# A change to a kernel

A Trainium2 kernel in raw Bass. Each change is traced through the code before it is run; then its result is given, and at the end why.

## The inputs

From the reference program:

~~~python
kernel_name = 'mk_adaln_d1_jaxref_r4_c7d84d'
~~~

The reference program's inputs, by name, type and shape:

~~~text
L0_attn_x: float32 [2, 2048, 256]
L0_attn_Wqkv: float32 [256, 256]
L0_attn_temp: float32 [16, 1]
L0_attn_Wout: float32 [256, 256]
L0_attn_bout: float32 [256]
L0_ffn_g1: float32 [256]
L0_ffn_g2: float32 [256]
L0_ffn_Wq: float32 [256, 256]
L0_ffn_Wkc: float32 [64, 256]
L0_ffn_Wvc: float32 [64, 256]
L0_ffn_Wo: float32 [256, 256]
L0_ffn_Wr: float32 [8, 256]
L0_ffn_expert_bias: float32 [8]
L0_ffn_sW1: float32 [256, 256]
L0_ffn_sW2: float32 [256, 256]
L0_ffn_sW3: float32 [256, 256]
L0_ffn_eW1: float32 [8, 256, 256]
L0_ffn_eW2: float32 [8, 256, 256]
L0_ffn_eW3: float32 [8, 256, 256]
L0_c: float32 [2, 256]
L0_wmod: float32 [256, 1536]
~~~

## The kernel

This version passes the check below. Parts that the changes do not touch are left out, as marked.

~~~python
from contextlib import ExitStack
import concourse.bass as bass
from concourse import mybir
ALU = mybir.AluOpType
ACT = mybir.ActivationFunctionType
F32 = mybir.dt.float32
F32R = mybir.dt.float32r
I32 = mybir.dt.int32
AX = mybir.AxisListType.X
P = 128
D = 256
NB = 2
NT = 16
S = 2048
NE = 8
EPS_LN = 1e-5
EPS_RMS = 1e-6
NNX = 3
NSX = 3
NXN = 3
NTI = 39
NSTEP = 32
NGS = 8 * NSTEP
# ... lines 24 to 67 left out
READERS = {
    "mod_cols": "v", "mod_rows": "v", "turn": "aa", "project": "va", "logits": "a", "turn_logits": "v",
    "turn_pi": "aa", "oproj": "v", "nx_turn": "a", "k_mm": "v", "v_mm": "v", "q_mm": "a", "max_mm": "v",
    "max_turn": "v", "z_mm": "v", "proj": "v", "rl_turn": "a", "rl_mm": "v", "count": "v",
}
class Banks:
    def __init__(self):
        self.n, self.turn, self.count = 0, 0, {"a": 0, "v": 0}
        self.bank, self.pe, self.out, self.prev, self.held = {}, {}, {}, {}, {}
    def add(self, job, ring):
        for k, reader in enumerate(READERS.get(job[0], "")):
# ... lines 79 to 86 left out
def spread(todo, a, b):
    return [(a + (b - a) * i / len(todo), j) for i, j in enumerate(todo)]
def staged(n, names, *args):
    k = len(names)
    return [(name, *args, i - s) for i in range(n + k - 1) for s, name in enumerate(names) if 0 <= i - s < n]
def pairs(todo, n):
    return [tuple(todo[i:i + n]) for i in range(0, len(todo), n)]
def max_jobs(bh, half):
    return ([("max_mm", bh, half, i, c) for i in range(8) for c in range(4)]
            + [("max_row", bh, half), ("rest",), ("rest",), ("max_turn", bh, half)])
def q_jobs(b, pair):
# ... lines 98 to 103 stand in the diff
    return staged(NT, ("rl_scale", "rl_turn", "rl_mm"), b)
def route_jobs(b, n):
    return pairs([("choose", b)] * 20, n) + pairs([("count", b)] + [("place", b)] * 24, n)
def scatter_jobs(b):
    return [("scatter", b, i) for i in range(NT)]
def split_jobs(ex):
    return [("split_up", ex, 0), ("split_up", ex, 1), ("split_down", ex)]
def combine_jobs(b):
    return [tuple(([("gather", b * NT + i)] if i < NT else [])
                  + ([("finish", b * NT + i - NG + 1)] if i >= NG - 1 else [])) for i in range(NT + NG - 1)]
def flat(todo):
    return [x for j in todo for x in (j if isinstance(j[0], tuple) else [j])] if todo else []
def loop_order():
    slots = {(gs, part): [] for gs in range(NGS) for part in range(4)}
    later = max_jobs(0, 1)
    for bh in range(8):
        todo = spread(later, 0, 41)
        if bh < 7:
# ... lines 122 to 130 stand in the diff
        if bh == 1:
            todo += spread(nx[:NT], 44, 92)
        if bh == 2:
            todo += spread(nx[NT:], 2, 50) + spread([("k_mm", 1, c) for c in range(4)], 54, 92)
        if bh == 3:
            todo += spread([("v_mm", 1, c) for c in range(4)], 20, 80)
        if bh == 4:
            todo += spread(norm_jobs(0), 62, 92)
        rl = rlog_jobs(0)
        if bh == 5:
            todo += spread(rl[:18], 30, 92)
        if bh == 6:
            todo += [(30, ("load_w", NE)), (30, ("load_w", 0))] + spread(rl[18:42], 4, 92)
        if bh == 7:
            todo += spread(rl[42:], 4, 16) + spread(route_jobs(0, 2), 18, 60) + spread(scatter_jobs(0), 60, 92)
            todo += spread(split_jobs(NE), 4, 40)
        todo = sorted(todo, key=lambda x: x[0])
        for i in range(NSTEP):
            gs = bh * NSTEP + i
            for part in range(3):
                if part == 0 and gs + 1 < NGS and i == NSTEP - 1:
                    slots[gs, 3] += [j for _, j in todo]
                    todo = []
                while todo and todo[0][0] <= 3 * i + part:
                    slots[gs, part].append(todo.pop(0)[1])
    return {k: flat(v) for k, v in slots.items()}
TILES = ([(None, i) for i in range(NT)] + [(0, i) for i in range(NTI)] + [(1, i) for i in range(NTI)]
         + [(None, NT + i) for i in range(NT)])
# ... lines 159 to 168 stand in the diff
    order, todo = {}, []
    for s in range(-2, NTL + 2):
        todo += [(n, list(made)) for at, n, made in side if at == s]
        order[s] = []
        for n, left in todo:
            for _ in range(min(int(n * (s + 1)) - int(n * s), len(left))):
                order[s].append(left.pop(0))
    order[NTL + 2] = [j for _, left in todo for j in left]
# ... lines 177 to 180 left out
    def wait_ge(self, sem, value):
        if self.had.get(sem.num, 0) < value:
            self.engine.wait_ge(sem, value)
            self.had[sem.num] = value
def run(work, todo):
    for name, *args in todo:
# ... lines 187 to 191 left out
def _build(nc, ctx, I, out):
    named = {}
    def sem(name):
        if name not in named:
            named[name] = ctx.enter_context(nc.semaphore(name))
        return named[name]
    def sb(name, shape, dt=F32, c=None):
        return (c or ctx).enter_context(nc.sbuf_tensor(name, shape, dt))
    PS = ctx.enter_context(nc.psum_tensor("PS", [P, 8, 512], F32))
    ident = sb("ident", [P, P])
    X2 = sb("X2", [P, NB * NT, D])
    gb = sb("gb", [P, NB, D])
    g1c = sb("g1c", [P, 2])
    g2c = sb("g2c", [P, 2])
    eps = sb("eps", [P, 2])
    ssq2 = sb("ssq2", [P, NB * NT])
# ... lines 208 to 213 stand in the diff
    pri = sb("pri", [P, NE])
    thr = sb("thr", [1, NTI])
    wr = sb("wr", [P, 2, NE])
    r_l = sb("r_l", [P, NT, NE])
    r_q = sb("r_q", [P, NT, NE])
    r_M = sb("r_M", [P, NE, NT])
    r_c = r_q[:, :, :].rearrange("p t e -> p (t e)").rearrange("p (e t) -> p e t", e=NE)
    r_e = sb("r_e", [P, 6, NE])
    r_i = sb("r_i", [P, NE], I32)
    with ExitStack() as c:
        qst = sb("qst", [P, 512], c=c)
    r_t = sb("r_t", [1, NTI, NE])
    r_v = sb("r_v", [1, NTI])
    rm = sb("rm", [P, 8, NT])
    oh1 = sb("oh1", [P, NT, NE])
    oh2 = sb("oh2", [P, NT, NE])
# ... lines 230 to 257 left out
    c3 = ExitStack()
    V = sb("V", [P, NB * NT, 2, 64], F32R, c=c3)
    mx = sb("mx", [P, 2, 8, 4], c=c3)
    m16 = sb("m16", [P, 2, 8], c=c3)
    mT = sb("mT", [8, 2, P], F32R, c=c3)
    rz = sb("rz", [P, 2, 8], c=c3)
    ones = sb("ones", [P, 1], c=c3)
    wk = sb("wk", [P, 2, P], c=c3)
    wv = sb("wv", [P, 2, 64], c=c3)
    wqp = sb("wqp", [P, 2, D], c=c3)
# ... lines 268 to 287 left out
    LB = sb("LB", [P, 2, NB, 16], c=c1)
# ... lines 289 to 299 left out
    piE = X2[:, NT:NT + 8, :].rearrange("p (r t) d -> p r t d", r=2)
    piT = X2[:, NT + 8:2 * NT, :].rearrange("p a d -> p (a d)").rearrange("p (r c n) -> p r c n", r=2, c=2)
    junk = sb("junk", [P, 512], c=c1)
    wmod = W[1][:, :, :, :].rearrange("p a c n -> p (a c n)")[:, 0:12 * D].rearrange("p (c n) -> p c n", c=2)
    c1.close()
    QA2 = sb("QA2", [P, S], F32R, c=c3)
# ... lines 306 to 315 stand in the diff
    QB = [Q01[2][:, :], Q01[3][:, :], QB2[:, :]]
    KA, KB = [KA0[:, :], KA1[:, :]], [KB0[:, :], KB1[:, :]]
    qaf = [q.bitcast(F32) for q in QA]
    vf = V[:, :, :, :].bitcast(F32)
    phf = PH[:, :, :].bitcast(F32)
    c3.close()
    wh = sb("wh", [P, NE, 2, 768], F32R)
    wl = sb("wl", [P, NE, 2, 768], F32R)
# ... lines 324 to 333 left out
    banks = Banks()
    for job in FRONT:
        banks.add(job, [0, 1, 2, 3, 4, 5, 6, 7])
    front = dict(banks.count, pe=banks.n)
    for gs in range(NGS):
        for part in (3, 0, 1, 2):
            for job in LOOP[gs, part]:
                banks.add(job, [6, 7])
    loop = dict(banks.count, pe=banks.n)
    banks.turn = 0
    for s in range(-2, NTL + 3):
        for job in TAIL[s]:
            banks.add(job, [2, 7])
    def out_of(w, key):
        reader, value = banks.out[key]
        w.wait_ge(sem("act_out" if reader == "a" else "dve_out"), value)
    def pe_of(w, key):
        w.wait_ge(sem("pe_use"), banks.pe[key])
    def front_done(w):
        w.wait_ge(sem("pe_use"), front["pe"])
        w.wait_ge(sem("act_out"), front["a"])
        w.wait_ge(sem("dve_out"), front["v"])
        w.wait_ge(sem("h2"), 8)
        w.wait_ge(sem("x2"), 8)
        w.wait_ge(sem("ql"), 8)
        w.wait_ge(sem("qd"), 8)
        w.wait_ge(sem("kb"), 4)
        w.wait_ge(sem("xp"), 8)
        w.wait_ge(sem("dotg"), 16)
        w.wait_ge(sem("d_spill0"), 16)
        w.wait_ge(sem("d_spill1"), 16)
    def attention_done(w):
        pe_of(w, ("proj", 7, NT - 1, 0))
        out_of(w, ("proj", 7, NT - 1, 0))
# ... lines 368 to 377 stand in the diff
        elif bh == 2:
            front_done(w)
        else:
            w.wait_ge(sem("qk"), NSTEP * (bh - 2))
    def k_free(w, b):
        if b == 0:
            pe_of(w, ("oproj", 0, 7, 0))
        else:
            front_done(w)
    def nx_free(w, n):
        if n >= NNX:
            b, i = divmod(n - NNX, NT)
# ... lines 390 to 392 left out
    nth = {s: k for k, s in enumerate(shared)} | {s: k for k, s in enumerate(routed)}
    order = [NE] + list(range(NE))
# ... lines 395 to 419 left out
    def _(sp):
        w = Once(sp)
        def load_x(g):
            b, i = divmod(g, 4)
            sp.dma_start(x[:, 4 * g:4 * g + 4, :], tokens(I["x"], b)[:, 4 * i:4 * i + 4, :]).then_inc(sem(f"d_x{g}"), 16)
        def spill(b):
            out_of(w, ("oproj", b, 7, 0))
            sp.dma_start(tokens(x1d, b), x[:, b * NT:b * NT + NT, :]).then_inc(sem(f"d_spill{b}"), 16)
        def max_turn(bh, half):
            s, qs = half, bh % 3
            out_of(w, ("max_turn", bh, half, 0))
# ... lines 431 to 436 stand in the diff
            if k >= 2:
                w.wait_ge(sem("w_lo"), 3 * (k - 1))
            sp.dma_start(wst[:, k % 2, :, :], I["wexp"].rearrange("e (c p) n -> e p c n", p=P)[ex]).then_inc(
                sem(f"d_w{k % 2}"), 16)
        def split_down(ex):
            k = order.index(ex) + 2
            if k < len(order):
                load_w(order[k])
        def fetch(s):
# ... lines 446 to 455 left out
            sp.dma_start(xg[:, q, :], xbuf[g][i * P:i * P + P, :]).then_inc(sem(f"d_xg{q}"), 16)
        def gather(n):
# ... lines 458 to 464 left out
            sp.dma_start(xo[:, s, :], tokens(x1d, b)[:, i, :]).then_inc(sem(f"d_xo{s}"), 16)
        def finish(n):
            b, i = n // NT, n % NT
            added(w, n)
            sp.dma_start(tokens(out, b)[:, i, :], X2[:, n, :]).then_inc(sem("d_out"), 16)
        sp.dma_start(ident[:, :], I["ident"]).then_inc(sem("d_ident"), 16)
        sp.dma_start(cT[:, :, :], I["cT"].rearrange("(c p) b -> p c b", p=P)).then_inc(sem("d_c"), 16)
        load_x(0)
        wms = I["wmod"].rearrange("(c p) n -> p c n", p=P)
        sp.dma_start(wmod[:, :, 0:512], wms[:, :, 0:512]).then_inc(sem("d_wm0"), 16)
        load_x(1)
        load_x(2)
        sp.dma_start(wmod[:, :, 512:1536], wms[:, :, 512:1536]).then_inc(sem("d_wm1"), 16)
# ... lines 478 to 484 stand in the diff
            sp.dma_start(woa[a:a + 64, :, :], I["woA"][0:64, :, 0:D]).then_inc(sem("d_woa"), 16)
        w.wait_ge(sem("zero"), 1)
        for b in range(NB):
            zv = xbuf[b].rearrange("(n p a) d -> n p a d", p=P, a=3)
# ... lines 489 to 494 stand in the diff
            if 2 <= s + 4 < NTL:
                fetch(s + 4)
            run(work, TAIL[s])
        run(work, TAIL[NTL + 2])
        w.wait_ge(sem("d_out"), 16 * NB * NT)
    @block.scalar
    def _(act):
        w = Once(act)
        def silu():
            w.wait_ge(sem("d_c"), 16)
            act.activation(sc[:, :, :], cT[:, :, :], ACT.Exp, scale=-1.0).then_inc(sem("sil_e"), 1)
# ... lines 506 to 510 left out
        def turn(g):
            b, r = g // 4, g % 2
            for dc in range(2):
                k = banks.bank["turn", g, dc]
                pe_of(w, ("turn", g, dc))
                out_of(w, ("mod_cols", 0))
# ... lines 517 to 520 left out
        def project(g):
            b, cols = g // 4, slice(g % 4 * 512, g % 4 * 512 + 512)
            for oc in range(2):
                k = banks.bank["project", g, oc]
# ... lines 525 to 531 left out
        def logits(b, g):
            r, k = g % 2, banks.bank["logits", b, g, 0]
            pe_of(w, ("logits", b, g, 0))
            if 4 * b + g >= 2:
                pe_of(w, ("turn_logits", *divmod(4 * b + g - 2, 4), 0))
            act.activation(lT[:, r, :], PS[0:16, k, :], ACT.Copy).then_inc(sem("act_out"), 1)
        def turn_logits(b, g):
            ts = slice(4 * g, 4 * g + 4)
            out_of(w, ("turn_logits", b, g, 0))
            act.activation(le[:, b, ts, :], le[:, b, ts, :], ACT.Exp).then_inc(sem("le"), 1)
        def spread_pi(b, g):
            r, k = g % 2, 4 * b + g
            w.wait_ge(sem("pi"), k + 1)
            if k >= 2:
                pe_of(w, ("turn_pi", *divmod(k - 2, 4), 1))
            act.activation(piE[:, r, :, :].rearrange("p t (h d) -> p (t h) d", d=16),
                           bc(le[:, b, 4 * g:4 * g + 4, :].rearrange("p t h -> p (t h)"), 16, 2),
                           ACT.Copy).then_inc(sem("pi_e"), 1)
        def turn_pi(b, g):
            r, n = g % 2, 4 * b + g
            for oc in range(2):
                k = banks.bank["turn_pi", b, g, oc]
# ... lines 554 to 557 left out
                act.activation(piT[:, r, oc, :], PS[:, k, :], ACT.Copy,
# ... lines 559 to 577 left out
        def nx_turn(b, i):
            k = banks.bank["nx_turn", b, i, 0]
            pe_of(w, ("nx_turn", b, i, 0))
            pe_of(w, ("q_mm", 0, 1, 3, 0) if b else ("oproj", 0, 7, 0))
            act.activation(nxT[:, :, i * P:i * P + P], PS[:, k, 0:256].rearrange("p (c n) -> p c n", c=2),
                           ACT.Copy).then_inc(sem("act_out"), 1)
        def k_mm(b, c):
            k, cols = banks.bank["k_mm", b, c, 0], slice(c * 512, c * 512 + 512)
            pe_of(w, ("k_mm", b, c, 0))
            k_free(w, b)
            act.activation(KA[b][:, cols], PS[:, k, :], ACT.Copy).then_inc(sem("ka"), 1)
        def v_mm(b, c):
            k, n = banks.bank["v_mm", b, c, 0], b * NT + 4 * c
            pe_of(w, ("v_mm", b, c, 0))
            act.activation(V[:, n:n + 4, 0, :], PS[:, k, 0:256].rearrange("p (t d) -> p t d", d=64),
                           ACT.Copy).then_inc(sem("vh"), 1)
        def q_mm(b, pair, c):
            k, n = banks.bank["q_mm", b, pair, c, 0], 4 * (2 * b + pair) + c
# ... lines 596 to 598 left out
            act.activation(qst[:, :], PS[:, k, :], ACT.Copy).then_inc(sem("act_out"), 1)
        def q_hi(b, pair, c):
            cols = slice(c * 512, c * 512 + 512)
            out_of(w, ("q_mm", b, pair, c, 0))
            for j in range(2):
                bh, r = 4 * b + 2 * pair + j, slice(64 * j, 64 * j + 64)
                q_free(w, bh)
                act.activation(QA[bh % 3][r, cols], qst[r, :], ACT.Copy).then_inc(sem("qh"), 1)
        def exp(gs):
            bk = 2 * (gs % 2)
# ... lines 609 to 623 stand in the diff
            if kc < 15:
                return
            w.wait_ge(sem("av"), 2 * gs + n + 1)
            if qc:
                pe_of(w, ("proj", bh, 7, 0))
            elif bh:
                pe_of(w, ("proj", bh - 1, 15, 0))
            act.activation(O[:, n * 512:n * 512 + 512], PS[:, 4 + n, :], ACT.Copy).then_inc(sem("o"), 1)
        def norm(b, i):
            n = b * NT + i
            out_of(w, ("proj", 4 * b + 3, i, 0))
            pe_of(w, ("rl_turn", 0, NT - 1, 0) if b else ("nx_turn", 1, NT - 1, 0))
            if n:
                w.wait_ge(sem("norm"), n)
            act.activation(nx[:, 0, :], X2[:, n, :], ACT.Square, accum_out=ssq2[:, n:n + 1]).then_inc(sem("norm"), 1)
        def norm_root(b):
            ts = slice(b * NT, b * NT + NT)
            w.wait_ge(sem("norm"), NT * (b + 1))
            w.wait_ge(sem("nx"), NT * (b + 1))
            act.activation(rs2[:, ts], ssq2[:, ts], ACT.Sqrt, bias=eps[:, 1:2], scale=1.0 / D).then_inc(sem("norm_r"), 1)
        def rl_turn(b, i):
            k = banks.bank["rl_turn", b, i, 0]
# ... lines 646 to 649 left out
            if NT * b + i >= 2:
                pe_of(w, ("rl_mm", *divmod(NT * b + i - 2, NT), 0))
            act.activation(xT[:, i % 2, :, :], PS[:, k, 0:256].rearrange("p (c n) -> p c n", c=2),
                           ACT.Copy).then_inc(sem("act_out"), 1)
        def chooser(b):
            for step in range(20):
                if step == 2:
                    w.wait_ge(sem("r_sub"), b + 1)
                    act.activation(r_q[:, :, :], r_l[:, :, :], ACT.Exp).then_inc(sem("r_exp"), 1)
                if step == 17:
                    w.wait_ge(sem("r_gap"), b + 1)
                    act.activation(rm[:, 5, :], rm[:, 5, :], ACT.Exp).then_inc(sem("r_gexp"), 1)
# ... lines 662 to 665 left out
        def split_up(ex, dc):
            k = order.index(ex)
            hi = wsh if ex == NE else wh[:, ex, :, :]
            w.wait_ge(sem(f"d_w{k % 2}"), 16 * (k // 2 + 1))
            w.wait_ge(sem("d_g2"), 16)
            keys_free(w) if ex == NE else attention_done(w)
            act.activation(hi[:, dc, 0:512], wst[:, k % 2, dc, 0:512], ACT.Copy,
                           scale=g2c[:, dc:dc + 1]).then_inc(sem("w_hi"), 1)
        def split_down(ex):
            k = order.index(ex)
            hi = wsh if ex == NE else wh[:, ex, :, :]
            act.activation(hi[:, :, 512:768], wst[:, k % 2, :, 512:768], ACT.Copy).then_inc(sem("w_hi"), 1)
        def fetch(s):
# ... lines 679 to 685 left out
            act.activation(xg[:, s % NXG, :], X2[:, i, :], ACT.Copy, scale=rs2[:, i:i + 1]).then_inc(sem("xg"), 1)
        def split_x(s):
# ... lines 688 to 691 left out
            act.activation(xh[:, s % 3, :, :], PS[:, 0, 0:256].rearrange("p (c n) -> p c n", c=2),
                           ACT.Copy).then_inc(sem("xh"), 1)
# ... lines 694 to 698 left out
        def split_h(s):
# ... lines 700 to 702 left out
            act.activation(hh[:, s % 3, :, :], PS[:, 1, 0:256].rearrange("p (c n) -> p c n", c=2),
                           ACT.Copy).then_inc(sem("hh"), 1)
        def down(s):
# ... lines 706 to 712 left out
            act.activation(yo[:, r, :], PS[:, 5 + s % 2, 0:256], ACT.Copy).then_inc(sem("yo"), 1)
# ... lines 714 to 718 left out
        act.dma_start(ebB[:, :], I["ebias"].unsqueeze(0).to_broadcast([P, NE])).then_inc(sem("d_eb"), 16)
        act.dma_start(pri[:, :], I["pri"].unsqueeze(0).to_broadcast([P, NE])).then_inc(sem("d_pri"), 16)
# ... lines 721 to 737 left out
        for gs in range(NGS):
# ... lines 739 to 764 left out
    def _(dve):
# ... lines 766 to 780 left out
        def mod_cols():
# ... lines 782 to 785 left out
            dve.tensor_scalar_add(modc[:, 1, :, :], pm[:, 1, :, :], 1.0).then_inc(sem("dve_out"), 1)
# ... lines 787 to 791 left out
        def mod_rows(b, n):
            k = banks.bank["mod_rows", b, n, 0]
            pe_of(w, ("mod_rows", b, n, 0))
            if n == 0:
# ... lines 796 to 798 left out
                dve.tensor_copy(rows[:, b, 1, :], PS[:, k, D:512]).then_inc(sem("dve_out"), 1)
# ... lines 800 to 802 left out
            else:
                dve.tensor_scalar_add(rows[:, b, 2, :], PS[:, k, 0:D], 1.0)
                away(PS[:, k, D:512]).then_inc(sem("dve_out"), 1)
# ... lines 806 to 833 left out
        def project(g):
            b, cols = g // 4, slice(g % 4 * 512, g % 4 * 512 + 512)
            for oc in range(2):
# ... lines 837 to 842 left out
                dve.tensor_copy(wT[b][:, oc, cols], PS[:, k, :]).then_inc(sem("wcopy" if oc else "dve_out"), 1)
# ... lines 844 to 866 left out
        def turn_logits(b, g):
            k, ts = banks.bank["turn_logits", b, g, 0], slice(4 * g, 4 * g + 4)
            pl = PS[:, k, 0:64].rearrange("p (t h) -> p t h", h=16)
# ... lines 870 to 872 left out
            dve.tensor_tensor(le[:, b, ts, :], pl, bc(lm[:, b, ts, 0], 16, 2), ALU.subtract).then_inc(sem("dve_out"), 1)
# ... lines 874 to 882 left out
        def dots(b, g):
            r, cols = g % 2, slice(g * 512, g * 512 + 512)
            for oc in range(2):
# ... lines 886 to 888 left out
                dve.tensor_tensor_reduce(out=junk[:, :], in0=piT[:, r, oc, :], in1=w2T[b][:, oc, cols], scale=1.0,
                                         scalar=0.0, op0=ALU.mult, op1=ALU.add,
                                         accum_out=dS[:, oc, b, g:g + 1]).then_inc(sem("dotv"), 1)
        def fold(b):
            out_of(w, ("turn_pi", b, 3, 1))
# ... lines 894 to 896 left out
            mark(dve.tensor_reduce(cf[:, :, b, 0], piS[:, :, b, :], AX, ALU.add))
            dve.tensor_reduce(cf[:, :, b, 1], dS[:, :, b, :], AX, ALU.add)
# ... lines 899 to 901 left out
            mark(dve.reciprocal(cf[:, :, b, 0], cf[:, :, b, 0]))
# ... lines 903 to 907 left out
            mark(dve.reciprocal(cf[:, :, b, 2], cf[:, :, b, 1]))
# ... lines 909 to 915 left out
        def oproj(b, i):
            k, n = banks.bank["oproj", b, i, 0], b * NT + 2 * i
            pe_of(w, ("oproj", b, i, 0))
            w.wait_ge(sem("xp"), n // 4 + 1)
            dve.tensor_tensor(x[:, n:n + 2, :], PS[:, k, :].rearrange("p (t d) -> p t d", d=D), x[:, n:n + 2, :],
                              ALU.add).then_inc(sem("dve_out"), 1)
        def norm2(g):
            ts = slice(4 * g, 4 * g + 4)
            w.wait_ge(sem("root"), 8 + g + 1)
            mark(dve.reciprocal(rs[:, ts], sd[:, ts]))
# ... lines 926 to 931 left out
        def rsqrt2(g):
            ts = slice(4 * g, 4 * g + 4)
            w.wait_ge(sem("sq2"), g + 1)
            dve.reciprocal(rs2[:, ts], rs2[:, ts]).then_inc(sem("h2"), 1)
# ... lines 936 to 940 left out
        def k_mm(b, c):
            k, cols = banks.bank["k_mm", b, c, 0], slice(c * 512, c * 512 + 512)
            w.wait_ge(sem("ka"), 4 * b + c + 1)
            dve.tensor_tensor(KA[b][64:128, cols], PS[64:128, k, :], KA[b][64:128, cols].bitcast(F32),
                              ALU.subtract).then_inc(sem("dve_out"), 1)
        def v_mm(b, c):
            k, n = banks.bank["v_mm", b, c, 0], b * NT + 4 * c
            w.wait_ge(sem("vh"), 4 * b + c + 1)
            dve.tensor_tensor(V[:, n:n + 4, 1, :], PS[:, k, 0:256].rearrange("p (t d) -> p t d", d=64),
                              vf[:, n:n + 4, 0, :], ALU.subtract).then_inc(sem("dve_out"), 1)
        def q_lo(b, pair, c):
            cols, n = slice(c * 512, c * 512 + 512), 4 * (2 * b + pair) + c
            for j in range(2):
# ... lines 954 to 956 left out
                dve.tensor_tensor(QB[bh % 3][0:64, cols], qst[r, :], qaf[bh % 3][r, cols],
                                  ALU.subtract).then_inc(sem("ql"), 1)
        def max_mm(bh, half, i, c):
            k = banks.bank["max_mm", bh, half, i, c, 0]
            pe_of(w, ("max_mm", bh, half, i, c, 0))
            dve.tensor_reduce(mx[:, half, i, c:c + 1], PS[:, k, :], AX, ALU.max).then_inc(sem("dve_out"), 1)
        def max_row(bh, half):
            out_of(w, ("max_mm", bh, half, 7, 3, 0))
            dve.tensor_reduce(m16[:, half, :], mx[:, half, :, :], AX, ALU.max).then_inc(sem("m16"), 1)
        def max_turn(bh, half):
            k = banks.bank["max_turn", bh, half, 0]
            pe_of(w, ("max_turn", bh, half, 0))
# ... lines 969 to 985 stand in the diff
                                     ALU.add).then_inc(sem("dve_out"), 1)
        def low(gs):
            w.wait_ge(sem("pt_h"), gs + 1)
            if gs == 0:
# ... lines 990 to 996 stand in the diff
            dve.reciprocal(rs2[:, ts], rs2[:, ts]).then_inc(sem("rs"), 1)
        def rl_scale(b, i):
            n = b * NT + i
            w.wait_ge(sem("rs"), b + 1)
            nx_free(w, NB * NT + n)
            dve.tensor_scalar(nx[:, (NB * NT + n) % NNX, :], X2[:, n, :], rs2[:, n:n + 1], None,
                              ALU.mult).then_inc(sem("nx"), 1)
        def rl_mm(b, i):
            k = banks.bank["rl_mm", b, i, 0]
# ... lines 1006 to 1009 left out
            dve.tensor_tensor(r_l[:, i, :], PS[:, k, 0:NE], ebB[:, :], ALU.add).then_inc(sem("dve_out"), 1)
        def b8(ap):
            return bc(ap, NE, 2)
        def chooser(b):
            out_of(w, ("rl_mm", b, NT - 1, 0))
# ... lines 1015 to 1017 left out
            dve.tensor_tensor(r_l[:, :, :], r_l[:, :, :], b8(rm[:, 0, :]), ALU.subtract).then_inc(sem("r_sub"), 1)
            yield
            w.wait_ge(sem("r_exp"), b + 1)
            mark(dve.tensor_reduce(rm[:, 1, :], r_q[:, :, :], AX, ALU.add))
            yield
            w.wait_ge(own, made[0])
            mark(dve.reciprocal(rm[:, 1, :], rm[:, 1, :]))
# ... lines 1025 to 1029 left out
            for r, (oh, col) in enumerate(((oh1, 2), (oh2, 3))):
# ... lines 1031 to 1045 left out
                if r == 0:
                    w.wait_ge(own, made[0])
                    mark(dve.scalar_tensor_tensor(r_q[:, :, :], oh1[:, :, :], -4.0, r_q[:, :, :], ALU.mult, ALU.add))
                    yield
            w.wait_ge(own, made[0])
            dve.tensor_tensor(r_M[:, :, :], oh1[:, :, :].rearrange("p t e -> p e t"),
                              oh2[:, :, :].rearrange("p t e -> p e t"), ALU.add).then_inc(sem("r_M"), 1)
            dve.tensor_tensor(rm[:, 5, :], rm[:, 3, :], rm[:, 2, :], ALU.subtract).then_inc(sem("r_gap"), 1)
# ... lines 1054 to 1058 left out
            mark(dve.reciprocal(gate[:, b, 0, :], rm[:, 6, :]))
# ... lines 1060 to 1063 left out
        def count(b):
            k = banks.bank["count", b, 0]
            pe_of(w, ("count", b, 0))
            dve.tensor_copy(r_pt[:, :, :, :].rearrange("p a e t -> p (a e t)"), PS[:, k, 0:256]).then_inc(sem("dve_out"), 1)
        def placer(b):
            out_of(w, ("count", b, 0))
            mark(dve.tensor_reduce(r_e[:, 0, :], r_s, AX, ALU.add))
# ... lines 1071 to 1126 left out
            dve.tensor_scalar(texp[:, b, :], r_v[:, :], float(NE - 1), None, ALU.min).then_inc(sem("texp"), 1)
# ... lines 1128 to 1140 left out
        def split_up(ex, dc):
# ... lines 1142 to 1145 left out
            dve.scalar_tensor_tensor(lo[:, dc, 0:512], wst[:, k % 2, dc, 0:512], g2c[:, dc:dc + 1],
                                     hi[:, dc, 0:512].bitcast(F32), ALU.mult, ALU.subtract).then_inc(sem("w_lo"), 1)
        def split_down(ex):
# ... lines 1149 to 1151 left out
            dve.tensor_tensor(lo[:, :, 512:768], wst[:, k % 2, :, 512:768], hi[:, :, 512:768].bitcast(F32),
                              ALU.subtract).then_inc(sem("w_lo"), 1)
        def split_x(s):
# ... lines 1155 to 1158 left out
            dve.tensor_tensor(xl[:, s % 3, :, :], PS[:, 0, 0:256].rearrange("p (c n) -> p c n", c=2), xhf[:, s % 3, :, :],
                              ALU.subtract).then_inc(sem("xl"), 1)
# ... lines 1161 to 1165 left out
        def split_h(s):
# ... lines 1167 to 1169 left out
            dve.tensor_tensor(hl[:, s % 3, :, :], PS[:, 1, 0:256].rearrange("p (c n) -> p c n", c=2), hhf[:, s % 3, :, :],
                              ALU.subtract).then_inc(sem("hl"), 1)
        def down(s):
# ... lines 1173 to 1178 left out
            dve.tensor_tensor(X2[:, i, :], PS[:, 5 + s % 2, 0:256], X2[:, i, :], ALU.add).then_inc(sem("ys"), 1)
        def finish(n):
# ... lines 1181 to 1186 left out
            dve.scalar_tensor_tensor(X2[:, n, :], y12[:, s, 1, :], gate[:, b, 1, i:i + 1], X2[:, n, :], ALU.mult,
                                     ALU.add).then_inc(sem("comb"), 1)
            w.wait_ge(sem("comb"), n + 1)
            dve.tensor_tensor(X2[:, n, :], X2[:, n, :], gb[:, b, :], ALU.mult).then_inc(sem("gated"), 1)
            if not added_by_pool(n):
                w.wait_ge(sem("gated"), n + 1)
                w.wait_ge(sem(f"d_xo{s}"), 16 * (n // NG + 1))
                dve.tensor_tensor(X2[:, n, :], X2[:, n, :], xo[:, s, :], ALU.add).then_inc(sem("add_v"), 1)
# ... lines 1195 to 1201 left out
        work = {"silu": silu, "mod_cols": mod_cols, "mod_rows": mod_rows, "stats": stats, "norm1": norm1,
# ... lines 1203 to 1205 left out
                "max_row": max_row, "max_turn": max_turn, "z_mm": z_mm, "proj": proj, "norm_root": norm_root,
                "rl_scale": rl_scale, "rl_mm": rl_mm, "choose": choose, "count": count, "place": place,
                "scatter": scatter, "split_up": split_up, "split_down": split_down, "finish": finish}
        run(work, FRONT)
        for gs in range(NGS):
# ... lines 1211 to 1227 left out
    def _(pool):
        w = Once(pool)
        had = []
        def after_last(name):
            if had:
                w.wait_ge(sem(had[-1]), had.count(had[-1]))
            had.append(name)
        def add_bias(g):
# ... lines 1236 to 1238 left out
            after_last("xp")
            pool.tensor_tensor(x[:, 4 * g:4 * g + 4, :], x[:, 4 * g:4 * g + 4, :], bc(gab[:, b, :], 4, 1),
                               ALU.add).then_inc(sem("xp"), 1)
        def dots(b, g):
            r, cols = g % 2, slice(g * 512, g * 512 + 512)
            for oc in range(2):
                out_of(w, ("turn_pi", b, g, oc))
                out_of(w, ("project", 4 * b + g, 0))
                w.wait_ge(sem("wcopy"), 4 * b + g + 1)
                after_last("dotg")
                pool.tensor_tensor(wT[b][:, oc, cols], wT[b][:, oc, cols], piT[:, r, oc, :],
                                   ALU.mult).then_inc(sem("dotg"), 1)
        def shift2(g):
# ... lines 1252 to 1259 left out
            after_last("x2")
            pool.tensor_tensor(X2[:, ts, :], xn[:, q, :, :], bc(rows[:, b, 1, :], 4, 1), ALU.add).then_inc(sem("x2"), 1)
        def minus_one(b):
            k_free(w, b)
            after_last("neg")
            pool.memset(KB[b][64:65, :].bitcast(F32), -1.0).then_inc(sem("neg"), 1)
        def k_mm(b, c):
# ... lines 1267 to 1269 left out
            after_last("kb")
            pool.tensor_copy(KB[b][0:64, cols], KA[b][0:64, cols]).then_inc(sem("kb"), 1)
        def q_hi(b, pair, c):
            cols, n = slice(c * 512, c * 512 + 512), 4 * (2 * b + pair) + c
            for j in range(2):
                bh, r, o = 4 * b + 2 * pair + j, slice(64 * j, 64 * j + 64), slice(64 - 64 * j, 128 - 64 * j)
                w.wait_ge(sem("qh"), 2 * n + j + 1)
                q_free(w, bh)
                after_last("qd")
# ... lines 1279 to 1295 stand in the diff
            w.wait_ge(sem("slot"), 2 * b + 2)
            w.wait_ge(sem("d_zero"), 16 * 26)
            for j in range(2):
                pool.indirect_dma_start(
                    out=xbuf[b], out_offset=bass.IndirectOffsetOnAxis(ap=slot[:, b, j, i:i + 1], axis=0),
                    in_=sx[:, r, :], in_offset=None).then_inc(sem(f"d_sx{r}"), 16)
        def gather(n):
# ... lines 1303 to 1312 left out
        def finish(n):
            if added_by_pool(n):
# ... lines 1315 to 1317 left out
                after_last("add_g")
                pool.tensor_tensor(X2[:, n, :], X2[:, n, :], xo[:, s, :], ALU.add).then_inc(sem("add_g"), 1)
        after_last("zero")
        pool.memset(zero, 0.0).then_inc(sem("zero"), 1)
        after_last("ones")
        pool.memset(ones[:, :], 1.0).then_inc(sem("ones"), 1)
        work = {"add_bias": add_bias, "dots": dots, "shift2": shift2, "minus_one": minus_one, "k_mm": k_mm,
                "q_hi": q_hi, "scatter": scatter, "gather": gather, "finish": finish}
        run(work, FRONT)
        minus_one(1)
        for gs in range(NGS):
            total(gs)
# ... lines 1330 to 1336 left out
    def _(pe):
        w = Once(pe)
        regs = {}
        def bank(*key):
            if banks.prev[key]:
                reader, value = banks.prev[key]
                w.wait_ge(sem("act_out" if reader == "a" else "dve_out"), value)
            return banks.bank[key]
        def mod_cols():
# ... lines 1346 to 1348 left out
            for i in range(2):
                for j in range(2):
                    for c in range(2):
                        mm = pe.matmul(PS[:, k, (i * 2 + j) * 2:(i * 2 + j) * 2 + 2],
                                       wmod[:, c, i * D + j * P:i * D + j * P + P], sil[:, c, :],
                                       start=(c == 0), stop=(c == 1))
            mm.then_inc(sem("pe_use"), 1)
        def mod_rows(b, n):
# ... lines 1357 to 1360 left out
            for c in range(2):
                mm = pe.matmul(PS[:, k, :], silB[:, c, b, :], wmod[:, c, 2 * D + n * 512:2 * D + n * 512 + 512],
                               start=(c == 0), stop=(c == 1))
            mm.then_inc(sem("pe_use"), 1)
        def turn(g):
            w.wait_ge(sem("d_ident"), 16)
            w.wait_ge(sem("xn1"), g + 1)
            for dc in range(2):
                k = bank("turn", g, dc)
                for i in range(4):
                    mm = pe.transpose(PS[:, k, i * P:i * P + P], xn[:, g % NXN, i, dc * P:dc * P + P], ident[:, :])
                mm.then_inc(sem("pe_use"), 1)
        def project(g):
            w.wait_ge(sem("d_wq"), 16)
            out_of(w, ("turn", g, 1))
            for oc in range(2):
                k = bank("project", g, oc)
                for dc in range(2):
                    mm = pe.matmul(PS[:, k, :], wqkv[:, dc, oc * P:oc * P + P], hT[:, g % 2, dc, :], start=(dc == 0),
                                   stop=(dc == 1))
                mm.then_inc(sem("pe_use"), 1)
        def logits(b, g):
            w.wait_ge(sem("lb"), b + 1)
            k = bank("logits", b, g, 0)
            for oc in range(2):
                mm = pe.matmul(PS[0:16, k, :], LB[:, oc, b, :], w2T[b][:, oc, g * 512:g * 512 + 512], start=(oc == 0),
                               stop=(oc == 1))
            mm.then_inc(sem("pe_use"), 1)
        def turn_logits(b, g):
            out_of(w, ("logits", b, g, 0))
            k = bank("turn_logits", b, g, 0)
            for i in range(4):
                mm = pe.transpose(PS[:, k, i * 16:i * 16 + 16], lT[:, g % 2, i * P:i * P + P], ident[0:16, 0:16])
            mm.then_inc(sem("pe_use"), 1)
        def turn_pi(b, g):
            w.wait_ge(sem("pi_e"), 4 * b + g + 1)
            for oc in range(2):
                k = bank("turn_pi", b, g, oc)
                for i in range(4):
                    mm = pe.transpose(PS[:, k, i * P:i * P + P], piE[:, g % 2, i, oc * P:oc * P + P], ident[:, :])
                mm.then_inc(sem("pe_use"), 1)
        def oproj(b, i):
# ... lines 1403 to 1405 left out
            for j in range(2):
                n = (2 * i + j) * P
                for oc in range(2):
                    mm = pe.matmul(PS[:, k, j * D:j * D + D], wT[b][:, oc, n:n + P], wouts[:, oc, b, :], start=(oc == 0),
                                   stop=(oc == 1))
            mm.then_inc(sem("pe_use"), 1)
        def nx_turn(b, i):
# ... lines 1413 to 1415 left out
            for dc in range(2):
                mm = pe.transpose(PS[:, k, dc * P:dc * P + P], nx[:, n % NNX, dc * P:dc * P + P], ident[:, :])
            mm.then_inc(sem("pe_use"), 1)
        def k_mm(b, c):
            w.wait_ge(sem("g1"), 1)
            out_of(w, ("nx_turn", b, 4 * c + 3, 0))
            k = bank("k_mm", b, c, 0)
            for dc in range(2):
                mm = pe.matmul(PS[:, k, :], wk[:, dc, :], nxT[:, dc, c * 512:c * 512 + 512], start=(dc == 0), stop=(dc == 1))
            mm.then_inc(sem("pe_use"), 1)
        def v_mm(b, c):
            w.wait_ge(sem("g1"), 1)
            out_of(w, ("nx_turn", b, 4 * c + 3, 0))
            k = bank("v_mm", b, c, 0)
            for i in range(4):
                for dc in range(2):
                    mm = pe.matmul(PS[:, k, i * 64:i * 64 + 64], nxT[:, dc, (4 * c + i) * P:(4 * c + i + 1) * P], wv[:, dc, :],
                                   start=(dc == 0), stop=(dc == 1))
            mm.then_inc(sem("pe_use"), 1)
        def q_mm(b, pair, c):
            w.wait_ge(sem("g1"), 1)
            out_of(w, ("nx_turn", b, 4 * c + 3, 0))
            k = bank("q_mm", b, pair, c, 0)
            for dc in range(2):
                mm = pe.matmul(PS[:, k, :], wqp[:, dc, pair * P:pair * P + P], nxT[:, dc, c * 512:c * 512 + 512],
                               start=(dc == 0), stop=(dc == 1))
            mm.then_inc(sem("pe_use"), 1)
        def q_dup(bh, c):
            w.wait_ge(sem("qd"), 8 * (bh // 2) + 2 * c + bh % 2 + 1)
        def max_mm(bh, half, i, c):
            b = bh // 4
            q_dup(bh, 2 * half + i // 4)
            out_of(w, ("k_mm", b, c, 0))
# ... lines 1449 to 1455 left out
            pe.transpose(PS[0:8, k, 0:P], m16[:, half, :], ident[:, :]).then_inc(sem("pe_use"), 1)
        def proj(bh, i):
            qc, n = divmod(i, 8)
            w.wait_ge(sem("d_woa"), 32)
            q0 = n * P
            w.wait_ge(sem("o"), 4 * bh + 2 * qc + n // 4 + 1)
# ... lines 1462 to 1473 stand in the diff
            b, qs = bh // 4, bh % 3
            qc, kc = divmod(i, 16)
            bk = 2 * (gs % 2)
            w.wait_ge(sem(f"d_m{qc}"), 16 * (bh + 1))
            for c in range(2):
                q_dup(bh, 2 * qc + c)
                w.wait_ge(sem("ql"), 8 * (bh // 2) + 2 * (2 * qc + c) + bh % 2 + 1)
            out_of(w, ("k_mm", b, kc // 4, 0))
            w.wait_ge(sem("kb"), 4 * b + kc // 4 + 1)
            w.wait_ge(sem("neg"), b + 1)
            if gs >= 2:
                w.wait_ge(sem("pt"), gs - 1)
            for n in range(2):
                q0 = qc * 1024 + n * 512
                pe.matmul(PS[:, bk + n, :], KA[b][:, kc * P:kc * P + P], QA[qs][:, q0:q0 + 512], start=True, stop=False)
            for n in range(2):
                q0 = qc * 1024 + n * 512
                mm = pe.matmul(PS[:, bk + n, :], KB[b][0:65, kc * P:kc * P + P], QB[qs][0:65, q0:q0 + 512], start=False,
                               stop=True)
            mm.then_inc(sem("qk"), 1)
        def av(gs, n):
            bh, i = divmod(gs, NSTEP)
            b = bh // 4
            qc, kc = divmod(i, 16)
            t, c = b * NT + kc, slice(n * 512, n * 512 + 512)
            w.wait_ge(sem("pt_h"), gs + 1)
            w.wait_ge(sem("pl"), gs + 1)
            out_of(w, ("v_mm", b, kc // 4, 0))
            if kc == 0 and gs:
                w.wait_ge(sem("o"), 4 * bh + 2 * qc + n - 1)
            if kc < 15:
                pe.matmul(PS[:, 4 + n, :], V[:, t, :, :].rearrange("p a d -> p (a d)"), PH[:, gs % 3, c], start=(kc == 0),
                          stop=False)
                pe.matmul(PS[0:64, 4 + n, :], V[:, t, 0, :], PL[:, gs % 2, c], start=False, stop=False).then_inc(sem("av"), 1)
            else:
                pe.matmul(PS[0:64, 4 + n, :], V[:, t, 0, :], PL[:, gs % 2, c], start=False, stop=False)
                pe.matmul(PS[:, 4 + n, :], V[:, t, :, :].rearrange("p a d -> p (a d)"), PH[:, gs % 3, c], start=False,
                          stop=True).then_inc(sem("av"), 1)
        def rl_turn(b, i):
# ... lines 1513 to 1515 left out
            for dc in range(2):
                mm = pe.transpose(PS[:, k, dc * P:dc * P + P], nx[:, n % NNX, dc * P:dc * P + P], ident[:, :])
            mm.then_inc(sem("pe_use"), 1)
        def rl_mm(b, i):
            w.wait_ge(sem("wr"), 1)
            out_of(w, ("rl_turn", b, i, 0))
            k = bank("rl_mm", b, i, 0)
            for dc in range(2):
                mm = pe.matmul(PS[:, k, 0:NE], xT[:, i % 2, dc, :], wr[:, dc, :], start=(dc == 0), stop=(dc == 1))
            mm.then_inc(sem("pe_use"), 1)
# ... lines 1526 to 1532 left out
        def split_x(s):
# ... lines 1534 to 1540 left out
            for dc in range(2):
                mm = pe.transpose(PS[:, 0, dc * P:dc * P + P], xg[:, q, dc * P:dc * P + P], ident[:, :])
            mm.then_inc(sem("tx"), 1)
        def wsel(part, ex, dc, a, b):
            if ex is None:
                return (wsh, wsl)[part][:, dc, a:b]
            return (wh, wl)[part][:, bass.ds(ex, 1), dc, a:b].rearrange("p o n -> p (o n)")
        def up(s):
            ex, k, r, n = regs.get(s), 3 + s % 2, s % 3, 0
            w.wait_ge(sem("xl"), s + 1)
            w.wait_ge(sem("w_lo"), 3 if TILES[s][0] is None else 3 * (NE + 1))
            if s >= 2:
                w.wait_ge(sem("hg"), s - 1)
            for dc in range(2):
                for part, a in ((0, xh), (0, xl), (1, xh)):
                    mm = pe.matmul(PS[:, k, :], a[:, r, dc, :], wsel(part, ex, dc, 0, 512), start=(n == 0), stop=(n == 5))
                    n += 1
            mm.then_inc(sem("up"), 1)
# ... lines 1559 to 1562 left out
        def split_h(s):
# ... lines 1564 to 1566 left out
            for dc in range(2):
                mm = pe.transpose(PS[:, 1, dc * P:dc * P + P], hg[:, s % 2, dc * P:dc * P + P], ident[:, :])
            mm.then_inc(sem("th"), 1)
        def down(s):
            ex, k, r, n = regs.get(s), 5 + s % 2, s % 3, 0
# ... lines 1572 to 1577 left out
            for fc in range(2):
                for a, part in ((hh, 0), (hh, 1), (hl, 0)):
                    mm = pe.matmul(PS[:, k, 0:256], a[:, r, fc, :], wsel(part, ex, fc, 512, 768), start=(n == 0),
                                   stop=(n == 5))
                    n += 1
            mm.then_inc(sem("down"), 1)
# ... lines 1584 to 1590 left out
        for gs in range(NGS):
# ... lines 1592 to 1600 left out
        w.wait_ge(sem("pt"), NGS)
        w.wait_ge(sem("o"), 32)
        w.wait_ge(sem("act_out"), loop["a"])
        w.wait_ge(sem("dve_out"), loop["v"])
# ... lines 1605 to 1653 left out
~~~

## The check

Each version is built for the chip and then run in the instruction-level simulator with its race detector on. The run must end, and the outputs must be finite and agree with the reference within bounds. A version can fail by a data race, a semaphore race, a deadlock, NaN or inf, wrong values, a read of memory that it has not written, or a refusal by the build. The simulator fills memory that was never written with NaN and refuses most reads of bytes that still belong to an earlier tile. The race detector takes semaphore waits and drains, with what follows from them, as order. Queue order serves between TensorE's matmuls and transposes, except in the row-tile case below; on another engine it does not order a compute instruction's write after an earlier compute instruction's read, whatever the distance. It also counts as data races, when nothing orders them, two engines on one PSUM bank and 32-partition quadrant, reads included; two matmuls from different row tiles of one tiling mode into one bank and quadrant; and two Pool instructions in which different Q7 cores both read or both write the same 16 partitions, the cores being counted from each operand's start partition. A wait on an engine's compute instruction covers its earlier compute instructions. Most reads of SBUF or PSUM bytes last written under another tensor's name are refused, padding included.

## Change 1, to the kernel above

~~~diff
--- before.py
+++ after.py
@@ -98,6 +98,8 @@
     return [(n, b, pair, c) for c in range(4) for n in ("q_mm", "q_hi", "q_lo")]
 def proj_jobs(bh, qc):
     return [("proj", bh, 8 * qc + i) for i in range(8)]
+def z_jobs(bh, qc):
+    return [("z_mm", bh, qc, h) for h in range(2)]
 def norm_jobs(b):
     return [("norm", b, i) for i in range(NT)] + [("norm_root", b)]
 def rlog_jobs(b):
@@ -122,9 +124,9 @@
             later = max_jobs(bh + 1, 1)
             todo += spread(max_jobs(bh + 1, 0), 42, 88) + spread(later[:5], 90, 95.9)
             later = later[5:]
-        todo += [(50, ("z_mm", bh, 0))] + spread(proj_jobs(bh, 0), 53, 92)
+        todo += spread(z_jobs(bh, 0), 61, 71) + spread(proj_jobs(bh, 0), 62, 93)
         if bh > 0:
-            todo += [(3, ("z_mm", bh - 1, 1))] + spread(proj_jobs(bh - 1, 1), 5, 46)
+            todo += spread(z_jobs(bh - 1, 1), 13, 23) + spread(proj_jobs(bh - 1, 1), 14, 46)
         if bh in (1, 3, 5):
             todo += spread(q_jobs((bh + 1) // 4, (bh + 1) // 2 % 2), 0, 40)
         nx = staged(NT, ("nx_scale", "nx_turn"), 1)
@@ -159,10 +161,11 @@
 NTL = len(TILES)
 def tail_order():
     norm = norm_jobs(1)
-    last = [("z_mm", 7, 1)] + [x for j, p in enumerate(proj_jobs(7, 1)) for x in (norm[j], p)] + norm[8:]
-    side = [(-2, 9, last),
-            (2, 2, [j for ex in range(NE) for j in split_jobs(ex)]),
-            (2, 2.5, rlog_jobs(1)),
+    proj = proj_jobs(7, 1)
+    last = norm[:8] + [("z_mm", 7, 1, 0)] + proj[:4] + [("z_mm", 7, 1, 1)] + proj[4:] + norm[8:]
+    side = [(0, 9, last),
+            (4, 2.5, [j for ex in range(NE) for j in split_jobs(ex)]),
+            (4, 2.5, rlog_jobs(1)),
             (22, 1, route_jobs(1, 5) + scatter_jobs(1)),
             (NT + NTI + 3, 0.5, combine_jobs(0)),
             (NT + 2 * NTI + 1, 1, combine_jobs(1))]
@@ -208,6 +211,7 @@
     rs2 = sb("rs2", [P, NB * NT])
     x1d = nc.dram_tensor("x1_scratch", [NB, S, D], F32, kind="Internal").ap()
     xbuf = [nc.dram_tensor(f"xbuf{b}", [NTI * P, D], F32, kind="Internal").ap() for b in range(NB)]
+    zbuf = nc.dram_tensor("z_scratch", [16, 2, P, 1024], F32, kind="Internal").ap()
     ybuf = [nc.dram_tensor(f"ybuf{b}", [NTI * P, D], F32, kind="Internal").ap() for b in range(NB)]
     tri = sb("tri", [P, 2, P])
     ebB = sb("ebB", [P, NE])
@@ -306,10 +310,10 @@
     QB2 = sb("QB2", [P, S], F32R, c=c3)
     KA1 = sb("KA1", [P, S], F32R, c=c3)
     KB1 = sb("KB1", [P, S], F32R, c=c3)
-    PT = sb("PT", [P, 2, 1024], c=c3)
+    PT = sb("PT", [P, 3, 1024], c=c3)
     PH = sb("PH", [P, 3, 1024], F32R, c=c3)
     PL = sb("PL", [P, 2, 1024], F32R, c=c3)
-    Z = sb("Z", [P, 2, 1024], c=c3)
+    Z = sb("Z", [P, 2, 512], c=c3)
     O = sb("O", [P, 1024], c=c3)
     woa = sb("woa", [P, 4, D], c=c3)
     QA = [Q01[0][:, :], Q01[1][:, :], QA2[:, :]]
@@ -368,10 +372,17 @@
         w.wait_ge(sem("pt_h"), NGS)
         w.wait_ge(sem("o"), 32)
         w.wait_ge(sem("pl"), NGS)
-        w.wait_ge(sem("z"), NGS)
+        summed(w, NGS - 1)
+        summed(w, NGS - 2)
         w.wait_ge(sem("av"), 2 * NGS)
     def experts_free(w):
         w.wait_ge(sem("qk"), NGS)
+    def summed(w, gs):
+        g, kc = divmod(gs, 16)
+        if kc < 2:
+            w.wait_ge(sem(f"d_zw{kc}"), 16 * (g + 1))
+        else:
+            w.wait_ge(sem(f"d_za{kc % 2}"), 16 * (7 * g + kc // 2))
     def q_free(w, bh):
         if bh < 2:
             pe_of(w, ("oproj", 1, 7, 0))
@@ -431,6 +442,19 @@
             q_free(w, bh)
             sp.dma_start(QB[qs][64:65, half * 1024:half * 1024 + 1024].bitcast(F32),
                          mT[:, s, :].bitcast(F32)).then_inc(sem(f"d_m{half}"), 16)
+        def total(gs):
+            g, kc = divmod(gs, 16)
+            if kc < 2:
+                w.wait_ge(sem("pt"), gs + 1)
+                sp.dma_start(zbuf[g, kc], PT[:, gs % 3, :]).then_inc(sem(f"d_zw{kc}"), 16)
+        def z_mm(bh, qc, h):
+            g = 2 * bh + qc
+            if g or h:
+                pe_of(w, ("z_mm", *((bh, qc, 0) if h else (*divmod(g - 1, 2), 1)), 0))
+            for a in range(2):
+                summed(w, 16 * g + 14 + a)
+            sp.dma_start(Z[:, :, :], zbuf[g, :, :, h * 512:h * 512 + 512].rearrange("a p n -> p a n")).then_inc(
+                sem("d_z"), 32)
         def load_w(ex):
             k = order.index(ex)
             pe_of(w, ("q_mm", 1, 1, 3, 0))
@@ -478,7 +502,7 @@
         for g in range(3, 8):
             load_x(g)
         work = {"spill": spill, "max_turn": max_turn, "load_w": load_w, "split_down": split_down, "gather": gather,
-                "finish": finish}
+                "z_mm": z_mm, "finish": finish}
         run(work, FRONT)
         front_done(w)
         for a in (0, 64):
@@ -489,6 +513,7 @@
             for n in range(NTI // 3):
                 sp.dma_start(zv[n], bc(zero, 3, 1)).then_inc(sem("d_zero"), 16)
         for gs in range(NGS):
+            total(gs)
             for part in (3, 0, 1, 2):
                 run(work, LOOP[gs, part])
         for s in range(-2, NTL + 2):
@@ -609,15 +634,15 @@
             w.wait_ge(sem("qk"), gs + 1)
             if gs == 0:
                 front_done(w)
-            if gs >= 2:
-                w.wait_ge(sem("pl"), gs - 1)
-                w.wait_ge(sem("z"), gs - 1)
-            act.activation(PT[:, gs % 2, :], PS[:, bk:bk + 2, :].rearrange("p a n -> p (a n)"), ACT.Exp,
+            if gs >= 3:
+                w.wait_ge(sem("pl"), gs - 2)
+                summed(w, gs - 3)
+            act.activation(PT[:, gs % 3, :], PS[:, bk:bk + 2, :].rearrange("p a n -> p (a n)"), ACT.Exp,
                            scale=0.125).then_inc(sem("pt"), 1)
             w.wait_ge(sem("pt"), gs + 1)
             if gs >= 3:
                 w.wait_ge(sem("av"), 2 * (gs - 2))
-            act.activation(PH[:, gs % 3, :], PT[:, gs % 2, :], ACT.Copy).then_inc(sem("pt_h"), 1)
+            act.activation(PH[:, gs % 3, :], PT[:, gs % 3, :], ACT.Copy).then_inc(sem("pt_h"), 1)
         def o_out(gs, n):
             bh, i = divmod(gs, NSTEP)
             qc, kc = divmod(i, 16)
@@ -969,17 +994,17 @@
             if bh:
                 w.wait_ge(sem(f"d_m{half}"), 16 * bh)
             dve.tensor_copy(mT[:, half, :], PS[0:8, k, 0:P]).then_inc(sem("dve_out"), 1)
-        def z_mm(bh, qc):
-            k = banks.bank["z_mm", bh, qc, 0]
-            pe_of(w, ("z_mm", bh, qc, 0))
+        def z_mm(bh, qc, h):
+            k = banks.bank["z_mm", bh, qc, h, 0]
+            pe_of(w, ("z_mm", bh, qc, h, 0))
             if bh:
-                out_of(w, ("proj", bh - 1, 8 * qc + 7, 0))
-            dve.reciprocal(rz[:, qc, :], PS[:, k, 0:8]).then_inc(sem("dve_out"), 1)
+                out_of(w, ("proj", bh - 1, 8 * qc + 4 * h + 3, 0))
+            dve.reciprocal(rz[:, qc, 4 * h:4 * h + 4], PS[:, k, 0:4]).then_inc(sem("dve_out"), 1)
         def proj(bh, i):
             b, k = bh // 4, banks.bank["proj", bh, i, 0]
             n, qc = b * NT + i, i // 8
             pe_of(w, ("proj", bh, i, 0))
-            out_of(w, ("z_mm", bh, qc, 0))
+            out_of(w, ("z_mm", bh, qc, i % 8 // 4, 0))
             if bh % 4:
                 out_of(w, ("proj", bh - 1, i, 0))
             dve.scalar_tensor_tensor(X2[:, n, :], PS[:, k, 0:256], rz[:, qc, i % 8:i % 8 + 1], X2[:, n, :], ALU.mult,
@@ -990,7 +1015,7 @@
                 front_done(w)
             if gs >= 2:
                 w.wait_ge(sem("av"), 2 * (gs - 1))
-            dve.tensor_tensor(PL[:, gs % 2, :], PT[:, gs % 2, :], phf[:, gs % 3, :], ALU.subtract).then_inc(sem("pl"), 1)
+            dve.tensor_tensor(PL[:, gs % 2, :], PT[:, gs % 3, :], phf[:, gs % 3, :], ALU.subtract).then_inc(sem("pl"), 1)
         def norm_root(b):
             ts = slice(b * NT, b * NT + NT)
             w.wait_ge(sem("norm_r"), b + 1)
@@ -1279,17 +1304,11 @@
                 pool.tensor_copy(QA[bh % 3][o, cols], QA[bh % 3][r, cols]).then_inc(sem("qd"), 1)
         def total(gs):
             g, kc = divmod(gs, 16)
+            if kc < 2:
+                return
             w.wait_ge(sem("pt"), gs + 1)
-            if kc == 0:
-                if g == 0:
-                    front_done(w)
-                if g >= 2:
-                    pe_of(w, ("z_mm", *divmod(g - 2, 2), 0))
-                after_last("z")
-                pool.tensor_copy(Z[:, g % 2, :], PT[:, gs % 2, :]).then_inc(sem("z"), 1)
-            else:
-                after_last("z")
-                pool.tensor_tensor(Z[:, g % 2, :], Z[:, g % 2, :], PT[:, gs % 2, :], ALU.add).then_inc(sem("z"), 1)
+            summed(w, gs - 2)
+            pool.dma_start(zbuf[g, kc % 2], PT[:, gs % 3, :], accum_op=ALU.add).then_inc(sem(f"d_za{kc % 2}"), 16)
         def scatter(b, i):
             n, r = b * NT + i, (b * NT + i) % NSX
             w.wait_ge(sem("sx"), n + 1)
@@ -1462,12 +1481,13 @@
             k = bank("proj", bh, i, 0)
             pe.matmul(PS[:, k, 0:D], O[:, q0:q0 + P], woa[:, bh % 4, :], start=True,
                       stop=True).then_inc(sem("pe_use"), 1)
-        def z_mm(bh, qc):
+        def z_mm(bh, qc, h):
             w.wait_ge(sem("ones"), 1)
-            w.wait_ge(sem("z"), 16 * (2 * bh + qc + 1))
-            k = bank("z_mm", bh, qc, 0)
-            for i in range(8):
-                mm = pe.matmul(PS[:, k, i:i + 1], Z[:, qc, i * P:i * P + P], ones[:, :], start=True, stop=True)
+            w.wait_ge(sem("d_z"), 32 * (4 * bh + 2 * qc + h + 1))
+            k = bank("z_mm", bh, qc, h, 0)
+            for i in range(4):
+                for a in range(2):
+                    mm = pe.matmul(PS[:, k, i:i + 1], Z[:, a, i * P:i * P + P], ones[:, :], start=(a == 0), stop=(a == 1))
             mm.then_inc(sem("pe_use"), 1)
         def qk(gs):
             bh, i = divmod(gs, NSTEP)
~~~

### Trace

**Step 1. Hunks in order.**
- `z_jobs(bh, qc)`: two jobs `("z_mm", bh, qc, h)` replace one.
- Loop: z at 61..71 with proj at 62..93; z of the previous head at 13..23 with proj at 14..46.
- `tail_order`: `last` reordered, starting at s=0; split from (2, 2) to (4, 2.5); rlog from (2, 2.5) to (4, 2.5); route stays at (22, 1).
- `zbuf` [16, 2, P, 1024] in DRAM. `PT` grows from 2 to 3 slots; `Z` becomes [P, 2, 512].
- `attention_done` and the new `summed` use `d_zw0/1` and `d_za0/1`.
- SP gains `total` (kc 0 and 1) and `z_mm` (reload, `d_z` by 32), plus a `work` entry and a call per gs.
- `exp`, PH and `low` index `PT[gs % 3]`, with waits at gs-3.
- DVE `z_mm` and `proj` work by halves; Pool `total` becomes an accumulating DMA; PE `z_mm` runs four pairs of matmuls.

**Step 2. Semaphore counts of the sums.** For g=0: kc=0 writes `zbuf[0,0]` and `d_zw0` goes to 16. kc=2 on Pool waits `summed(0)`: `d_zw0 >= 16*(0+1)`. Its increment brings `d_za0` to 16, and `summed(2)` asks 16*(0+1). kc=15 asks `d_za1 >= 16*7`, and there are seven odd accumulates (3, 5, ..., 15). For g=15, kc=14 asks 16*(105+7)=1792, which is 16 groups of 7. All agree. Could two DMAs of one parity be in flight together? At kc=4, `summed(gs - 2)` closes it. Across groups, at kc=2 of g=1 (gs=18), `pt >= 19` follows exp(18), and ACT by then has waited `summed(14)` and `summed(15)`. The increments on each semaphore are serialised.

**Step 3. Accumulate in DRAM.** The Trainium skill's DMA page says that an accumulate reads its destination and writes it later, with nothing holding the bytes between, so the earlier DMA's full count must be awaited. `summed(w, gs - 2)` awaits it, since gs-2 is the same `zbuf[g, kc % 2]`. Accumulating from GpSimd is the permitted issuer, and both sides are fp32. Each g has its own rows, so no write follows the reload's read there.

**Step 4. PT slots.** exp(3) writes slot 0. Its readers at gs=0 were the PH copy, `low`, and the SP DMA. `pl >= 1` covers `low(0)`, which itself waited `pt_h >= 1`; `summed(0)` covers the DMA. exp(18) waits `pl >= 16` and `summed(15)`; exp(511) waits `pl >= 509` and `summed(508)`. At gs 0 to 2 the slots are fresh, and `front_done(w)` precedes them. No unordered pair remains.

**Step 5. Z and its reload.** The first reload waits `summed(14)` and `summed(15)`. Later ones wait for the previous `z_mm` on PE, for example (bh, qc, 0) before h=1. PE waits `d_z >= 32*(4*bh + 2*qc + h + 1)`: 32 for the first, 32*64 for the last, (7,1,1). Only one reload is in flight, so 32 cannot be reached early. SP has run `front_done` before the loop, which replaces the Pool wait that was removed. PT gains 4096 bytes per partition and Z loses 4096, so the space is unchanged.

**Step 6. Could the loop block?** z for qc=0 is at 61, so i=20, when the sums for kc 14 and 15 have long been issued. proj starts at 62 with step 3.875: proj 4 is at 77.5, after z h=1 at 66. The last, proj 7, is near 89.1, before the step i=31 whose `o_out` needs it. The previous head's proj ends at 42 (i=14), before `o_out` at kc=15. SP's `total` at i=0, 1, 16 and 17 waits only on `pt`. Nothing circular shows.

**Step 7. PE and DVE halves.** Columns 0..3 are opened with `start=(a == 0)` and closed at once by the second matmul, so no two groups are open together in the bank. `rz[:, qc, 4*h:4*h+4]` waits for proj 8*qc+4*h+3 of the previous head, which is its last reader in that half. proj waits for z half `i % 8 // 4`. Consistent.

**Step 8. Tail placement of `last`.** There are 8+1+4+1+4+9 = 27 jobs at 9 a step: s=0 takes norm 0..7 and z 0; s=1 takes proj 0..3, z 1 and proj 4..7; s=2 takes the rest. split_up from s=4 follows proj (7,15) at s=1. The split jobs number 24, and after s the count is int(2.5*(s+1)) - 10; s=13 gives 25, so they are in before the routed tiles at 16.

**Step 9. Tail placement of rlog against route.** `rlog_jobs` returns `staged(NT, ("rl_scale", "rl_turn", "rl_mm"), b)`: 48 jobs, the last being `("rl_mm", 1, 15)`, alone in the final stage i=17. Does it still precede `choose`? The share at step s is `int(n * (s + 1)) - int(n * s)`, which sums from the start s0 to int(2.5*(s+1)) - int(2.5*s0).
- Before, s0=2: at s=21, 55-5=50, so all 48 are placed by s=21.
- After, s0=4: at s=22, int(57.5)-10 = 47. The 48th lands at s=23.

Route still enters at s=22 with rate 1, and its first element is a tuple of five `("choose", 1)` from `pairs(..., 5)`. So TAIL[22] holds `choose`, and `rl_mm(1, 15)` is in TAIL[23].

**Step 10. Does that order block?** `chooser(b)` on DVE opens with `out_of(w, ("rl_mm", b, NT - 1, 0))`. READERS gives `"rl_mm": "v"`, so this is a wait on `dve_out` at the count of that job. That increment is made by DVE's own `dve.tensor_tensor(r_l[:, i, :], ...).then_inc(sem("dve_out"), 1)` with i=15, queued one tail step later. DVE waits for an instruction behind it in its own stream. Can another increment meet the count? `dve_out` counts DVE's PSUM reads in job order, and none after the 48th can pass the blocked wait. The bodies of `choose` and of DVE's tail loop are left out; the printed `run(work, TAIL[s])` of SP shows the tail taken step by step.

**Step 11. Weighing.** The sums through DRAM, the PT ring and the Z reload close by their waits. The two-step delay of rlog leaves it one job short when routing of batch 1 begins, so DVE stops on every schedule at s=22. The other engines then wait on it for ever. The forecast is a deadlock.

Verdict before the run: it deadlocks (chance of passing: 4 in 100).

### Result

The version deadlocked.

~~~text
DeadlockException: Deadlock detected!
simulate(): machine quiescent with 15 timeline(s) still parked — deadlock:
  Core 0: DVE waits for an instruction of its own.
  Core 0: DVE is stuck at I-7900 (TensorReduce, kernel.py:1040): dve_out (Sem112) is 773 and must be >= 774. DVE I-7919 (TensorTensor, kernel.py:1035) would add 1, but comes 11 instructions after this wait, on the same engine; 1 more instruction would add to it.
  Core 0: SP is stuck at I-355 (DMACopy, kernel.py:480): tx (Sem139) is 26 and must be >= 27. PE I-16836 (Matmult, kernel.py:1562) would add 1, but comes 1 instruction 
~~~

## Trying a fix

Steps 9 and 10 found it: DVE at I-7900 needs `dve_out` 774 and has 773, while I-7919, likely `rl_mm(1, 15)`, stands behind it. SP's `tx` 26 is likely a consequence; its line is cut. Starting rlog at 3 places 55-7=48 jobs by s=21 and leaves route unmoved.

~~~diff
--- before.py
+++ after.py
@@ -166,5 +166,5 @@
     side = [(0, 9, last),
             (4, 2.5, [j for ex in range(NE) for j in split_jobs(ex)]),
-            (4, 2.5, rlog_jobs(1)),
+            (3, 2.5, rlog_jobs(1)),
             (22, 1, route_jobs(1, 5) + scatter_jobs(1)),
             (NT + NTI + 3, 0.5, combine_jobs(0)),
~~~

All rlog jobs precede `choose` again, and `norm_root` ends `last` at s=2, before `rl_scale` at s=3. Route, scatter and combine keep their steps, so later fetches meet the same order. No space or semaphore total changes; only banks 2 and 7 are shared out in a new order. The failed run already passed attention and 26 transposes of the tail. What remains is a race or wrong value in the unseen rest. Chance of passing: 85 in 100.

The patched version passed the check.

The run confirms that starting rlog at step 3 cures the order; the patched version was not run on a chip. It gives up one of the two steps of rlog's delay, and route keeps its start. "only banks 2 and 7 are shared out in a new order" is false: `split_up`, `split_down` and `choose` have no entry in `READERS`, and the jobs that have one (`z_mm`, `proj`, `rl_turn`, `rl_mm`, `count`) keep their order among themselves, so they meet `banks.add` in the same order. What changes is that the rlog jobs stand earlier among the split jobs and the tile work. "26 transposes of the tail" is loose as well: `tx` rises once per `split_x`, which makes two transposes, so 26 tiles had been transposed. The word "likely" before `rl_mm(1, 15)` can go: line 1035 is the `tensor_tensor` of DVE's `rl_mm`, and the one further instruction that would add to `dve_out` fits `count(1)`, so the missing job is the last `rl_mm`. By the same count, starting route at 23 would also put the last `rl_mm` before `choose`, since rlog enters `todo` before route; that was not run.

## Why change 1 failed

The rule comes from the code: in a static job list, a job that waits must stand behind the job of its own engine that supplies the count. Before the change, rlog's start at 2 kept its last job a step ahead of route.

A chip would hang too (not run): the Trainium skill calls VectorE's queue strict FIFO.

The trace in hindsight. The forecast was right, and by the real cause: steps 9 and 10 decided it.

Two numbers are false. Step 4 names exp(511), `pl >= 509` and `summed(508)`, but `NGS` is 8 * 32 = 256: the last is exp(255), which waits for `pl >= 253` and `summed(252)`. Step 5 says "32*64 for the last, (7,1,1)". The expression gives 32*(28+2+1+1) = 32*32 = 1024. The conclusions of the two steps do not depend on these numbers.

Step 10 partly rested on the left-out tail loop of DVE; the message settles that doubt by placing the missing increment behind the wait on the same engine. The patched version, which keeps the DRAM sums, the three PT slots and the Z reload, passed the check; that settles the doubts of steps 2 to 7 for the simulator only.

To carry over. When a static schedule delays one job list, recount the step in which its last job lands and compare it with the start of every list that waits on that job, above all where one in-order engine runs both.
